# Residual loads, next-sweep x loads and output stores move from the GpSimd queue to the Activation queue; the adapter gathers run ahead on GpSimd

A Trainium2 kernel in raw Bass, reviewed for correctness before it was run.

## The reference

~~~python
import numpy as np
import jax
import jax.numpy as jnp
def _softmax(x, axis=-1):
    return jax.nn.softmax(x, axis=axis)
def _gelu(x):
    return jax.nn.gelu(x, approximate=True)
def _silu(x):
    return jax.nn.silu(x)
def _sigmoid(x):
    return jax.nn.sigmoid(x)
def _layernorm(x, axis=-1, eps=1e-05):
    m = jnp.mean(x, axis=axis, keepdims=True)
    v = jnp.var(x, axis=axis, keepdims=True)
    return (x - m) / jnp.sqrt(v + eps)
def _scatter_add(tgt, idx, src, axis=0):
    return tgt.at[idx].add(src)
def _segment_sum(src, seg, n):
    return jax.ops.segment_sum(src, seg, n)
kernel_name = 'mk_cond_resid_d2_seqx_r4_2b70ec'
def setup_inputs(seed: int=0):
    np.random.seed(seed)
    _w = jnp.asarray
    def _rec_inputs():
        import jax
        import jax.numpy as jnp
        _rk = jax.random.key(seed)
        x = -0.0003929 + 0.9999 * jax.random.normal(jax.random.fold_in(_rk, 1), (32, 64, 1024), jnp.float32)
        _lenS = 64 - jax.random.randint(jax.random.fold_in(_rk, 7), (32,), 0, max(1, 64 // 4) + 1, jnp.int32)
        _lenS2 = 64 - jax.random.randint(jax.random.fold_in(_rk, 8), (32,), 0, max(1, 64 // 4) + 1, jnp.int32)
        itok_B_8_3872 = jax.random.randint(jax.random.fold_in(_rk, 11), (32,), 8, 3873, jnp.int32)
        itok_B_2_6 = jax.random.randint(jax.random.fold_in(_rk, 12), (32,), 2, 7, jnp.int32)
        return (x, itok_B_8_3872, itok_B_2_6)
    x, itok_B_8_3872, itok_B_2_6 = _rec_inputs()
    def _L0_cond_setup():
        import math
        import jax, jax.numpy as jnp
        import numpy as np
        H, N, B, L = (64, 64, 16, 1024)
        DT_MIN, DT_MAX = (0.001, 0.1)
        def _get_kernel(log_dt, C, log_A_real, A_imag, length):
            Cc = C[..., 0] + 1j * C[..., 1]
            dt = jnp.exp(log_dt)
            A = -jnp.exp(log_A_real) + 1j * A_imag
            dtA = A * dt[:, None]
            P = dtA[:, :, None] * jnp.arange(length, dtype=jnp.float32)
            Cs = Cc * (jnp.exp(dtA) - 1.0) / A
            K = 2.0 * jnp.einsum('hn,hnl->hl', Cs, jnp.exp(P)).real
            return K
        key = jax.random.key(seed)
        ks = jax.random.split(key, 6)
        u = jax.random.normal(ks[0], (B, H, L), dtype=jnp.float32)
        length = jax.random.randint(ks[1], (B,), 0, L)
        log_dt = jax.random.uniform(ks[2], (H,), dtype=jnp.float32) * (math.log(DT_MAX) - math.log(DT_MIN)) + math.log(DT_MIN)
        C = jax.random.normal(ks[3], (H, N, 2), dtype=jnp.float32)
        log_A_real = jnp.log(0.5 * jnp.ones((H, N), dtype=jnp.float32))
        A_imag = math.pi * jnp.broadcast_to(jnp.arange(N, dtype=jnp.float32), (H, N))
        D = jax.random.normal(ks[4], (H,), dtype=jnp.float32)
        return {'u': u, 'length': length, 'log_dt': log_dt, 'C': C, 'log_A_real': log_A_real, 'A_imag': A_imag, 'D': D}
    _L0_cond_all = _L0_cond_setup()
    _L0_cond_in = {k: v for k, v in _L0_cond_all.items() if k in ('log_dt', 'C', 'log_A_real', 'A_imag', 'D')}
    del _L0_cond_all
    def _L1_cond_setup():
        import jax, jax.numpy as jnp
        import numpy as np
        B, N, H, F = (4, 128, 1024, 2752)
        L, R, RANK = (1, 16, 16)
        SCALE = 0.5
        key = jax.random.key(seed)
        ks = jax.random.split(key, 12)
        nrm = lambda k, shape, fan: jax.random.normal(k, shape, jnp.float32) * fan ** (-0.5)
        inp = {'x': jax.random.normal(ks[0], (B, N, H), jnp.float32), 'W_gate': nrm(ks[1], (F, H), H), 'W_up': nrm(ks[2], (F, H), H), 'W_down': nrm(ks[3], (H, F), F), 'A_gate': nrm(ks[4], (L, R, RANK, H), H), 'B_gate': nrm(ks[5], (L, R, F, RANK), RANK), 'A_up': nrm(ks[6], (L, R, RANK, H), H), 'B_up': nrm(ks[7], (L, R, F, RANK), RANK), 'A_down': nrm(ks[8], (L, R, RANK, F), F), 'B_down': nrm(ks[9], (L, R, H, RANK), RANK), 'lora_indices': jax.random.randint(ks[10], (B,), 0, R), 'layer_idx': 0}
        return inp
    _L1_cond_all = _L1_cond_setup()
    _L1_cond_in = {k: v for k, v in _L1_cond_all.items() if k in ('W_gate', 'W_up', 'W_down', 'A_gate', 'B_gate', 'A_up', 'B_up', 'A_down', 'B_down')}
    del _L1_cond_all
    return {'x': x, 'itok_B_8_3872': itok_B_8_3872, 'itok_B_2_6': itok_B_2_6, 'L0_cond_log_dt': _L0_cond_in['log_dt'], 'L0_cond_C': _L0_cond_in['C'], 'L0_cond_log_A_real': _L0_cond_in['log_A_real'], 'L0_cond_A_imag': _L0_cond_in['A_imag'], 'L0_cond_D': _L0_cond_in['D'], 'L1_cond_W_gate': _L1_cond_in['W_gate'], 'L1_cond_W_up': _L1_cond_in['W_up'], 'L1_cond_W_down': _L1_cond_in['W_down'], 'L1_cond_A_gate': _L1_cond_in['A_gate'], 'L1_cond_B_gate': _L1_cond_in['B_gate'], 'L1_cond_A_up': _L1_cond_in['A_up'], 'L1_cond_B_up': _L1_cond_in['B_up'], 'L1_cond_A_down': _L1_cond_in['A_down'], 'L1_cond_B_down': _L1_cond_in['B_down']}
def reference(x, itok_B_8_3872, itok_B_2_6, L0_cond_log_dt, L0_cond_C, L0_cond_log_A_real, L0_cond_A_imag, L0_cond_D, L1_cond_W_gate, L1_cond_W_up, L1_cond_W_down, L1_cond_A_gate, L1_cond_B_gate, L1_cond_A_up, L1_cond_B_up, L1_cond_A_down, L1_cond_B_down):
    import jax
    import jax.numpy as jnp
    def _L0_cond_ref(u, length, log_dt, C, log_A_real, A_imag, D):
        import math
        import jax, jax.numpy as jnp
        import numpy as np
        H, N, B, L = (64, 64, 16, 1024)
        DT_MIN, DT_MAX = (0.001, 0.1)
        def _get_kernel(log_dt, C, log_A_real, A_imag, length):
            Cc = C[..., 0] + 1j * C[..., 1]
            dt = jnp.exp(log_dt)
            A = -jnp.exp(log_A_real) + 1j * A_imag
            dtA = A * dt[:, None]
            P = dtA[:, :, None] * jnp.arange(length, dtype=jnp.float32)
            Cs = Cc * (jnp.exp(dtA) - 1.0) / A
            K = 2.0 * jnp.einsum('hn,hnl->hl', Cs, jnp.exp(P)).real
            return K
        Bq, Hq, Lq = u.shape
        mask = (jnp.arange(Lq) < length[:, None]).astype(u.dtype)
        u_m = u * mask[:, None, :]
        kernel = _get_kernel(log_dt, C, log_A_real, A_imag, Lq)
        n = 2 * Lq
        k_f = jnp.fft.rfft(kernel, n=n)
        u_f = jnp.fft.rfft(u_m, n=n)
        y = jnp.fft.irfft(u_f * k_f, n=n)[..., :Lq]
        y = y + u_m * D[:, None]
        return y * mask[:, None, :]
    def _L1_cond_ref(x, W_gate, W_up, W_down, A_gate, B_gate, A_up, B_up, A_down, B_down, lora_indices, layer_idx):
        import jax, jax.numpy as jnp
        import numpy as np
        B, N, H, F = (4, 128, 1024, 2752)
        L, R, RANK = (1, 16, 16)
        SCALE = 0.5
        def lora_add(base, inp, A, B):
            Ab = A[layer_idx][lora_indices]
            Bb = B[layer_idx][lora_indices]
            t = jnp.einsum('bri,bni->bnr', Ab, inp)
            return base + jnp.einsum('bor,bnr->bno', Bb, t) * SCALE
        gate = lora_add(jnp.einsum('bnh,fh->bnf', x, W_gate), x, A_gate, B_gate)
        up = lora_add(jnp.einsum('bnh,fh->bnf', x, W_up), x, A_up, B_up)
        act = jax.nn.silu(gate) * up
        down = lora_add(jnp.einsum('bnf,hf->bnh', act, W_down), act, A_down, B_down)
        return down
    x = x + _L0_cond_ref(x, itok_B_8_3872, L0_cond_log_dt, L0_cond_C, L0_cond_log_A_real, L0_cond_A_imag, L0_cond_D)
    x = x + _L1_cond_ref(x, L1_cond_W_gate, L1_cond_W_up, L1_cond_W_down, L1_cond_A_gate, L1_cond_B_gate, L1_cond_A_up, L1_cond_B_up, L1_cond_A_down, L1_cond_B_down, itok_B_2_6, 0)
    return x
_drawn_inputs = setup_inputs
def setup_inputs(seed=0):
    import zlib
    import numpy as np
    out = dict(_drawn_inputs(seed))
    spreads = {'L0_cond_log_A_real': (-0.6931471824645996, 0.2)}
    factors = {}
    for name, (base, spread) in spreads.items():
        noise = np.random.default_rng([zlib.crc32(name.encode()), seed]).standard_normal(out[name].shape)
        drawn = base * np.exp(spread * noise) if base else spread * noise
        out[name] = jnp.asarray(drawn.astype(out[name].dtype))
    for name, factor in factors.items():
        out[name] = (out[name] * factor).astype(out[name].dtype)
    return out
~~~

## The kernel before

This version passed the check below.

Parts that the change does not touch are left out, as marked.

~~~python
from contextlib import ExitStack
import numpy as np
import concourse.bass as bass
from concourse import mybir
F32 = mybir.dt.float32
F32R = mybir.dt.float32r
I32 = mybir.dt.int32
ALU = mybir.AluOpType
ACT = mybir.ActivationFunctionType
P = 128
B, H, L = 32, 64, 1024
F = 2752
R, RANK = 16, 16
C = L // P
G = 8
BG = B // G
SW = 4
T = B * H // SW
HB = H * BG
FT = F // P
FR = F - FT * P
KT = FT + 1
NS = 64
NA = 32
KPAD = P + L
HG = 8
NG = H // HG
NTT = 4
NCV = 4
GU0 = 3
TD0 = GU0 + 2 * FT
DN0 = TD0 + 3
UNITS = DN0 + 3 * C
NSLOT = 3
UW = 10
assert UNITS % NSLOT == 0 and GU0 % NSLOT == 0 and (2 * FT) % 6 == 0
GUT = C + 1
TDT = (8, 8, 6)
DNT = (8, 8, 7)
EV_TG, EV_TU, EV_L, EV_GU, EV_TD, EV_Y = 0, 1, 2, 3, 3 + FT, 5 + FT
EVS = EV_Y + C
HIS = 4 + FT
SIL = 2 + FT
GATHERS = 17
ACS = 1 + FT
CA, CB, CPOS, CMASK, CPH, CAL, CBE, CNAL = 0, 32, 64, 72, 80, 81, 82, 83
NC_ = 84
MAGIC = 12582912.0
TWO_PI = 6.283185307179586
PI_A = 6.28125
PI_B = 1014 / 2 ** 19
PI_C = TWO_PI - PI_A - PI_B
LN_A = 0.693359375
LN_B = 0.6931471805599453 - LN_A
SIN_SCALE = float(np.nextafter(np.float32(TWO_PI), np.float32(0)))
def build(nc, xt_d, xn_d, idx_d, len_d, par_d, cst_d, wgu_d, wl_d, bgu_d, wd_d, wdl_d, bd_d,
          ag_d, au_d, ad_d, out_d):
    k_d = nc.dram_tensor("k_pad", [H, KPAD], F32, kind="Internal")
    x1_d = nc.dram_tensor("x1_keep", [P, G, C, HB], F32, kind="Internal").ap()
    bgs_d = nc.dram_tensor("bgu_sel", [SW, FT + 1, P, 2 * P], F32, kind="Internal").ap()
    bds_d = nc.dram_tensor("bd_sel", [SW, C, P, 2, P], F32, kind="Internal").ap()
    ags_d = nc.dram_tensor("a_gate_sel", [SW, P, C * P], F32, kind="Internal").ap()
    aus_d = nc.dram_tensor("a_up_sel", [SW, P, C * P], F32, kind="Internal").ap()
    ads_d = nc.dram_tensor("a_down_sel", [SW, P, KT * P], F32, kind="Internal").ap()
    k_ap = k_d.ap()
    with ExitStack() as ctx:
        START = (nc.sbuf_base + 31) // 32 * 32
        ARENA = 206 * 1024
        ctx.enter_context(nc.sbuf_tensor("arena", [P, ARENA], mybir.dt.uint8))
        class Region:
            def __init__(self, start):
                self.at = start
            def take(self, name, shape, dt=F32):
                t = nc.alloc_sbuf_tensor_at(name, [P, *shape], dt, offset=self.at)
                self.at += (int(np.prod(shape)) * 4 + 31) // 32 * 32
                assert self.at <= START + ARENA, (name, self.at)
                return t
        common = Region(START)
        raw = common.take("raw", [NSLOT, UW * P])
# ... lines 80 to 93 left out
        zero = a.take("zero", [P])
        sm = {n: a.take("sm_" + n, [2 * H if n in ("z", "ek", "er", "ep", "es") else H]) for n in (
            "z", "ek", "er", "ep", "es", "dre", "dim", "r", "rc", "v", "kk", "cs", "sn", "ed", "er1", "ei",
            "nr", "ni", "u1", "u2", "u3", "u4", "ar", "den", "c1", "c2")}
# ... lines 98 to 106 left out
        actlo = b.take("actlo", [KT, T], F32R)
        b.at = max(b.at, split_at)
        xhi = b.take("xhi", [C, T], F32R)
        xlo = b.take("xlo", [C, T], F32R)
# ... lines 111 to 114 left out
        atmp = b.take("atmp", [3, T])
        xstage = b.take("xstage", [2, T])
        xres = b.take("xres", [2, T])
        ostage = b.take("ostage", [2, T])
        ps = [ctx.enter_context(nc.psum_tensor(f"ps{i}", [P, 512], F32)) for i in range(8)]
        def sem(name):
            return ctx.enter_context(nc.semaphore(name))
# ... lines 122 to 139 left out
        s_x1 = sem("s_x1")
        s_x1st = sem("s_x1st")
        s_bg = sem("s_bg")
        s_al = sem("s_al")
        s_acp = sem("s_acp")
        s_ast = sem("s_ast")
# ... lines 146 to 148 left out
        s_unit = sem("s_unit")
        s_ev = sem("s_ev")
        s_hi = sem("s_hi")
        s_sil = sem("s_sil")
        s_t = sem("s_t")
        s_act = sem("s_act")
        s_xhi = sem("s_xhi")
        s_xlo = sem("s_xlo")
        s_xst = [sem(f"s_xst{i}") for i in range(2)]
        s_xres = [sem(f"s_xres{i}") for i in range(2)]
        s_out = [sem(f"s_out{i}") for i in range(2)]
        block = ctx.enter_context(nc.Block())
        @block.sync
        def _(sp):
            sp.dma_start(idx[0:1, 0:B], idx_d).then_inc(s_idx, 16)
            sp.dma_start(cst[:, :], cst_d).then_inc(s_in, 16)
            sp.dma_start(par[:, :, :], par_d).then_inc(s_in, 16)
            sp.dma_start(leni[:, :], bass.AP(tensor=len_d.tensor, offset=0, ap=[[0, P], [1, B]])).then_inc(s_in, 16)
            for g in range(0, G, 2):
                sp.dma_start(xt[:, g:g + 2], xt_d[:, g:g + 2]).then_inc(s_xt, 16)
# ... lines 169 to 171 left out
            def toeplitz(h, slot):
                src = bass.AP(tensor=k_d, offset=h * KPAD + 1, ap=[[1, P], [1, L]])
                sp.dma_start(tt[:, slot, :], src).then_inc(s_tt[slot], 16)
            def residual(q, slot):
                sp.dma_start(xn[:, slot, :, :], xn_d[q]).then_inc(s_xn[slot], 16)
            sp.wait_ge(s_kst, 16)
            for h in range(HG):
# ... lines 179 to 181 left out
                if h % NTT == 0:
                    residual(h // NTT, h // NTT)
            with sp.Fori(1, NG) as g:
                sp.wait_ge(s_kst, 16 * (g + 1))
                for i in range(HG):
# ... lines 187 to 191 left out
            def load(j, m, first, second, n0):
                slot = m % NSLOT
                if n0 is not None:
                    sp.wait_ge(s_wlo, n0 - NSLOT + 1)
                for dst, src in (first, second):
                    sp.dma_start(raw[:, slot, dst[0] * P:dst[1] * P], src).then_inc(s_raw[slot], 16)
            def head_units(j, n0):
                sp.wait_ge(s_bg, 16 * GATHERS * (j + 1))
                for m, src in ((0, ags_d), (1, aus_d)):
                    load(j, m, ((0, 4), src[j, :, 0:4 * P]), ((4, 8), src[j, :, 4 * P:8 * P]),
                         None if n0 is None else n0 + m)
                load(j, 2, ((0, 8), wl_d), ((8, 10), bgs_d[j, FT]), None if n0 is None else n0 + 2)
            def body_units(j):
                n0 = UNITS * j
                with sp.Fori(0, FT // 3) as t:
                    for q in range(6):
                        half = q % 2
# ... lines 209 to 213 left out
                for u, k in enumerate(TDT):
                    load(j, TD0 + u, ((0, 4), ads_d[j, :, k0 * P:(k0 + 4) * P]),
                         ((4, k), ads_d[j, :, (k0 + 4) * P:(k0 + k) * P]), n0 + TD0 + u)
                    k0 += k
                with sp.Fori(0, C) as c:
                    for u in range(3):
                        n = n0 + DN0 + 3 * c + u
                        if u < 2:
                            load(j, DN0 + u, ((0, 4), wd_d[c, :, u * 8 * P:(u * 8 + 4) * P]),
                                 ((4, 8), wd_d[c, :, (u * 8 + 4) * P:(u + 1) * 8 * P]), n)
                        else:
                            load(j, DN0 + u, ((0, 5), wd_d[c, :, 16 * P:21 * P]),
                                 ((5, 7), bds_d[j, c].rearrange("p g n -> p (g n)")), n)
            sp.wait_ge(s_ast, 16 * 3 * SW)
            head_units(0, None)
            with sp.Fori(0, SW - 1) as j:
                body_units(j)
                head_units(j + 1, UNITS * (j + 1))
            body_units(SW - 1)
        @block.gpsimd
        def _(pool):
            pool.memset(zero[:, :], 0.0).then_inc(s_zero, 1)
            pool.wait_ge(s_idx, 16)
            pool.wait_ge(s_xt, 16 * 4)
            def gather_b(j):
                pool.dma_start(bds_d[j, :, 0:FR, :, :], wdl_d).then_inc(s_bg, 16)
                for b8 in range(8):
                    r = pool.value_load(idx[0:1, bass.ds(8 * j + b8, 1)], min_val=0, max_val=R - 1)
                    pool.dma_start(bgs_d[j, :, b8 * RANK:(b8 + 1) * RANK, :], bgu_d[r]).then_inc(s_bg, 16)
                    p0 = FR + (b8 % BG) * RANK
                    pool.dma_start(bds_d[j, :, p0:p0 + RANK, b8 // BG, :], bd_d[r]).then_inc(s_bg, 16)
            gather_b(0)
            for m, (src, dst, kt) in enumerate(((ag_d, ags_d, C), (au_d, aus_d, C), (ad_d, ads_d, KT))):
                if m:
                    pool.wait_ge(s_ast, 16 * SW * m)
                pool.dma_start(a_all[:, 0:kt, :], src).then_inc(s_al, 16)
                pool.wait_ge(s_al, 16 * (m + 1))
                with pool.Fori(0, SW) as j:
                    pool.wait_ge(s_ast, 16 * (SW * m + j))
                    sel = a_sel[:, 0:kt * P].rearrange("p (k n) -> p k n", n=P)
                    for b8 in range(8):
                        r = pool.value_load(idx[0:1, bass.ds(8 * j + b8, 1)], min_val=0, max_val=R - 1)
                        pool.tensor_copy(sel[:, :, b8 * RANK:(b8 + 1) * RANK],
                                         a_all[:, 0:kt, bass.ds(r * RANK, RANK)]).then_inc(s_acp, 1)
                    pool.wait_ge(s_acp, 8 * (SW * m + j + 1))
                    pool.dma_start(dst[j], a_sel[:, 0:kt * P]).then_inc(s_ast, 16)
            pool.wait_ge(s_ast, 16 * 3 * SW)
            pool.wait_ge(s_x1, H)
            for j in range(SW):
                pool.dma_start(x1_d[:, 2 * j:2 * j + 2],
                               xt[:, 2 * j:2 * j + 2].rearrange("p g c h b -> p g c (h b)")).then_inc(s_x1st, 16)
            pool.wait_ge(s_x1st, 16 * SW)
            def x1_chunk(j, c):
                return x1_d[:, bass.ds(2 * j, 2), c, :]
            def store(j, c):
                pool.wait_ge(s_ev, EVS * j + EV_Y + c + 1)
                pool.dma_start(out_d[:, bass.ds(2 * j, 2), c, :],
                               ostage[:, c % 2, :].rearrange("p (g n) -> p g n", g=2)).then_inc(s_out[c % 2], 16)
            def sweep(j, last):
                for c in range(C):
                    pool.wait_ge(s_ev, EVS * j + (EV_Y + c - 1 if c >= 2 else 0))
                    pool.dma_start(xres[:, c % 2, :].rearrange("p (g n) -> p g n", g=2),
                                   x1_chunk(j, c)).then_inc(s_xres[c % 2], 16)
                    if not last:
                        pool.wait_ge(s_xlo, C * (j + 1) + max(c - 1, 0))
                        pool.dma_start(xstage[:, c % 2, :].rearrange("p (g n) -> p g n", g=2),
                                       x1_chunk(j + 1, c)).then_inc(s_xst[c % 2], 16)
                    if c:
                        store(j, c - 1)
                store(j, C - 1)
            with pool.Fori(0, SW - 1) as j:
                gather_b(j + 1)
                sweep(j, False)
            sweep(SW - 1, True)
            for i in range(2):
                pool.wait_ge(s_out[i], 16 * SW * C // 2)
        @block.tensor
        def _(pe):
            def k_group(g):
                pe.wait_ge(s_tab, g + 1)
                for i in range(HG):
                    last = nc.tensor.matmul(ps[7][0:NA, i * NA:(i + 1) * NA], tb["gg"][:, i, :], tb["e2"][:, i, :],
                                            start=True, stop=True)
                last.then_inc(s_kmm, 1)
            def conv(h, slot, wait, first=False):
                pe.wait_ge(s_tt[slot], wait)
                if not first:
                    pe.wait_ge(s_cev, h - NCV + 1)
                for d in range(C):
                    mov = xt[:, :, 0:C - d, h, :].rearrange("p g c b -> p c g b")
                    last = nc.tensor.matmul(ps[slot][:, d * B:C * B], tt[:, slot, d * P:(d + 1) * P], mov,
                                            start=(d == 0), stop=(d == C - 1), skip_group_check=True)
                last.then_inc(s_conv, 1)
            k_group(0)
            k_group(1)
            pe.wait_ge(s_xt, 16 * 4)
            for h in range(NTT):
                conv(h, h, 16, first=True)
            for h in range(NTT, HG):
                conv(h, h % NTT, 32)
            k_group(2)
            with pe.Fori(1, NG - 2) as g:
                for i in range(HG):
                    conv(HG * g + i, i % NTT, 16 * (2 * g + i // NTT + 1))
                k_group(g + 2)
            for g in (NG - 2, NG - 1):
                for i in range(HG):
                    conv(HG * g + i, i % NTT, 16 * (2 * g + i // NTT + 1))
            def passes(out, slot, k, hi, lo, start, stop, rows=P):
                w_hi = whi[0:rows, slot, k * P:(k + 1) * P]
                w_lo = wlo[0:rows, slot, k * P:(k + 1) * P]
                nc.tensor.matmul(out, w_hi, hi, start=start, stop=False, skip_group_check=True)
                nc.tensor.matmul(out, w_hi, lo, start=False, stop=False, skip_group_check=True)
                return nc.tensor.matmul(out, w_lo, hi, start=False, stop=stop, skip_group_check=True)
            def x_tiles(bank, slot, stop):
                for k in range(C):
                    last = passes(ps[bank][:, :], slot, k, xhi[:, k, :], xlo[:, k, :], k == 0, stop and k == C - 1)
                return last
            def sweep(j):
                n0 = UNITS * j
                for m in range(2):
                    pe.wait_ge(s_wlo, n0 + m + 1)
                    for k in range(C):
                        if m == 0:
                            pe.wait_ge(s_xlo, C * j + k + 1)
                        last = passes(ps[m][:, :], m, k, xhi[:, k, :], xlo[:, k, :], k == 0, k == C - 1)
                    last.then_inc(s_unit, 1)
                pe.wait_ge(s_wlo, n0 + 3)
                x_tiles(2, 2, False)
                pe.wait_ge(s_t, 3 * j + 2)
                passes(ps[2][:, :], 2, 8, tghi[:, 0, :], tglo[:, 0, :], False, False)
                passes(ps[2][:, :], 2, 9, tghi[:, 1, :], tglo[:, 1, :], False, True).then_inc(s_unit, 1)
                with pe.Fori(0, FT // 3) as t:
                    for q in range(6):
                        bank, slot = (GU0 + q) % 6, q % NSLOT
                        pe.wait_ge(s_wlo, n0 + GU0 + 6 * t + q + 1)
                        if q % 2 == 0:
                            pe.wait_ge(s_ev, EVS * j + 3 * t + q // 2 + 1)
                        x_tiles(bank, slot, False)
                        passes(ps[bank][:, :], slot, C, tghi[:, q % 2, :], tglo[:, q % 2, :],
                               False, True).then_inc(s_unit, 1)
                k0 = 0
                for u, kt in enumerate(TDT):
                    pe.wait_ge(s_wlo, n0 + TD0 + u + 1)
                    pe.wait_ge(s_act, ACS * j + min(k0 + kt + 1, ACS))
                    for k in range(kt):
                        kk, rows = k0 + k, P if k0 + k < FT else FR
                        last = passes(ps[6][:, :], u, k, acthi[0:rows, kk, :], actlo[0:rows, kk, :],
                                      kk == 0, kk == FT, rows)
                    last.then_inc(s_unit, 1)
                    k0 += kt
                def output(c, bank):
                    for u, kt in enumerate(DNT):
                        pe.wait_ge(s_wlo, n0 + DN0 + 3 * c + u + 1)
                        if u == 0:
                            pe.wait_ge(s_ev, EVS * j + EV_Y + c - 1)
                        for k in range(min(kt, FT - 8 * u)):
                            last = passes(ps[bank][:, :], u, k, acthi[:, 8 * u + k, :], actlo[:, 8 * u + k, :],
                                          u + k == 0, False)
                        if u == 2:
                            pe.wait_ge(s_t, 3 * j + 3)
                            for g in range(2):
                                cols = slice(g * HB, (g + 1) * HB)
                                last = passes(ps[bank][:, cols], u, 5 + g, acthi[:, FT, cols], actlo[:, FT, cols],
                                              False, True)
                        last.then_inc(s_unit, 1)
                with pe.Fori(0, C // 2) as c2:
                    output(2 * c2, 7)
                    output(2 * c2 + 1, 6)
            with pe.Fori(0, SW) as j:
                sweep(j)
        @block.scalar
        def _(act):
            act.wait_ge(s_small, 1)
            nc.scalar.activation(sm["sn"][:, :], sm["r"][:, :], ACT.Sin, scale=SIN_SCALE).then_inc(s_smallA, 1)
            nc.scalar.activation(sm["cs"][:, :], sm["rc"][:, :], ACT.Sin, scale=SIN_SCALE).then_inc(s_smallA, 1)
            def tables(g):
                act.wait_ge(s_arg, g + 1)
                nc.scalar.activation(tb["m1"][:], tb["q1"][:], ACT.Exp).then_inc(s_trig, 1)
                nc.scalar.activation(tb["m2"][:], tb["q2"][:], ACT.Exp).then_inc(s_trig, 1)
                nc.scalar.activation(tb["s1"][:], tb["f"][:], ACT.Sin, scale=SIN_SCALE).then_inc(s_trig, 1)
                nc.scalar.activation(tb["co1"][:], tb["fc"][:], ACT.Sin, scale=SIN_SCALE).then_inc(s_trig, 1)
                nc.scalar.activation(tb["s2"][:], tb["f3"][:], ACT.Sin, scale=SIN_SCALE).then_inc(s_trig, 1)
                act.wait_ge(s_ksb, g + 1)
                dst = k_ap[bass.ds(HG * g, HG), P:KPAD].rearrange("h (a b) -> a h b", b=NA)
                act.dma_start(dst, ksb[0:NA, :, :]).then_inc(s_kst, 16)
                act.wait_ge(s_kst, 16 * (g + 1))
            with act.Fori(0, NG) as g:
                tables(g)
            def split_hi(unit, m, cols, first=False):
                loads, n = unit
                slot = m % NSLOT
                act.wait_ge(s_raw[slot], loads)
                if not first:
                    act.wait_ge(s_unit, n - NSLOT + 1)
                nc.scalar.activation(whi[:, slot, 0:cols * P], raw[:, slot, 0:cols * P], ACT.Copy).then_inc(s_whi, 1)
            def unit(j, m, t=0):
                return (UNITS // NSLOT * 32 * j + 32 * (m // NSLOT + 1) + 64 * t, UNITS * j + m + 6 * t)
            def t_hi(j, e):
                act.wait_ge(s_ev, EVS * j + e + 1)
                nc.scalar.activation(tghi[:, e, :], atmp[:, e, :], ACT.Copy).then_inc(s_hi, 1)
            def act_hi(j, ev, k, slot, rows=P):
                act.wait_ge(s_ev, ev + 1)
                nc.scalar.activation(acthi[0:rows, bass.ds(k, 1), :].rearrange("p a n -> p (a n)"),
                                     atmp[0:rows, slot, :], ACT.Copy).then_inc(s_hi, 1)
            def x_hi(c, src):
                nc.scalar.activation(xhi[:, c, :], src, ACT.Copy).then_inc(s_xhi, 1)
            def steps_gu(j, t, look):
                for q in range(6):
                    m = GU0 + 1 + q
                    look(m + 2, t)
                    act.wait_ge(s_unit, UNITS * j + m + 6 * t)
                    i3, bank = q // 2, (GU0 + q) % 6
                    if q % 2 == 0:
                        nc.scalar.activation(sg[:, i3, :], ps[bank][:, :], ACT.Silu).then_inc(s_sil, 1)
                    else:
                        act_hi(j, EVS * j + EV_GU + 3 * t + i3, 3 * t + i3, i3)
            def sweep(j, last):
                def look(m, t=0):
                    if m < UNITS:
                        cols = (GUT if m < TD0 else TDT[m - TD0] if m < DN0 else DNT[(m - DN0) % 3])
                        cols = UW if m == 2 else C if m < 2 else cols
                        split_hi(unit(j, m, t), m, cols)
                    elif not last:
                        split_hi(unit(j + 1, m - UNITS), m, C)
                look(2)
                act.wait_ge(s_unit, UNITS * j + 1)
                look(3)
                t_hi(j, 0)
                look(4)
                t_hi(j, 1)
                look(5)
                act.wait_ge(s_unit, UNITS * j + 3)
                nc.scalar.activation(sg[0:FR, 2, :], ps[2][0:FR, :], ACT.Silu).then_inc(s_sil, 1)
                nc.scalar.activation(upc[0:FR, :], ps[2][FR:P, :], ACT.Copy).then_inc(s_sil, 1)
                act.wait_ge(s_x1st, 16 * SW)
                act_hi(j, EVS * j + EV_L, FT, 2, FR)
                with act.Fori(0, FT // 3 - 1) as t:
                    steps_gu(j, t, look)
                steps_gu(j, FT // 3 - 1, lambda m, t: look(m + 6 * t))
                for m in (46, 47, 48):
                    look(m + 2)
                act.wait_ge(s_ev, EVS * j + EV_TD + 2)
                nc.scalar.activation(acthi[FR:P, FT, :], atmp[FR:P, 0, :], ACT.Copy).then_inc(s_hi, 1)
                for c in range(C):
                    if not last:
                        act.wait_ge(s_xst[c % 2], 16 * (C // 2) * j + 16 * (c // 2 + 1))
                        x_hi(c, xstage[:, c % 2, :])
                    for m in range(DN0 + 3 * c + 1, DN0 + 3 * c + 4):
                        if m + 2 < UNITS + 2:
                            look(m + 2)
            act.wait_ge(s_x1, H)
            act.wait_ge(s_ast, 16 * 3 * SW)
            for c in range(C):
                x_hi(c, xt[:, 0:2, c, :, :].rearrange("p g h b -> p g (h b)"))
                if c < 2:
                    split_hi(unit(0, c), c, C, first=True)
            with act.Fori(0, SW - 1) as j:
                sweep(j, False)
            sweep(SW - 1, True)
        @block.vector
        def _(dve):
            V = nc.vector
            count = [0]
            def link(ins):
                count[0] += 1
                ins.then_inc(s_chain, 1)
                dve.wait_ge(s_chain, count[0])
            dve.wait_ge(s_in, 16 * 3)
            def exp(dst, z, n):
                k, r, p, s = (sm[x][:, 0:n] for x in ("ek", "er", "ep", "es"))
                link(V.tensor_scalar(p, z, 88.0, -87.0, ALU.min, ALU.max))
                link(V.tensor_scalar(k, p, 1.4426950408889634, MAGIC, ALU.mult, ALU.add))
                link(V.tensor_scalar(k, k, MAGIC, None, ALU.subtract))
                link(V.scalar_tensor_tensor(r, k, -LN_A, p, ALU.mult, ALU.add))
                link(V.scalar_tensor_tensor(r, k, -LN_B, r, ALU.mult, ALU.add))
                link(V.tensor_scalar(p, r, 1.0 / 5040, 1.0 / 720, ALU.mult, ALU.add))
                for f in (120, 24, 6, 2, 1):
                    link(V.tensor_tensor(p, p, r, ALU.mult))
                    link(V.tensor_scalar(p, p, 1.0 / f, None, ALU.add))
                link(V.tensor_tensor(p, p, r, ALU.mult))
                link(V.tensor_scalar(p, p, 1.0, None, ALU.add))
                link(V.tensor_scalar(s, k, 127.0, None, ALU.add))
                link(V.tensor_copy(eki[:, 0:n], s))
                link(V.tensor_scalar(eki[:, 0:n], eki[:, 0:n], 23, None, ALU.logical_shift_left))
                link(V.tensor_tensor(dst, p, eki[:, 0:n].bitcast(F32), ALU.mult))
            dt, are = sm["z"][:, 0:H], sm["z"][:, H:2 * H]
            exp(sm["z"][:, :], par[:, 0:2, :].rearrange("p a h -> p (a h)"), 2 * H)
            link(V.tensor_scalar(sm["ar"][:], are, -1.0, None, ALU.mult))
            link(V.tensor_tensor(sm["dre"][:], sm["ar"][:], dt, ALU.mult))
            link(V.tensor_tensor(sm["dim"][:], par[:, 2, :], dt, ALU.mult))
            kk, v, r, rc = (sm[x][:] for x in ("kk", "v", "r", "rc"))
            link(V.tensor_scalar(kk, sm["dim"][:], 1.0 / TWO_PI, MAGIC, ALU.mult, ALU.add))
            link(V.tensor_scalar(kk, kk, MAGIC, None, ALU.subtract))
            link(V.scalar_tensor_tensor(v, kk, -PI_A, sm["dim"][:], ALU.mult, ALU.add))
            link(V.scalar_tensor_tensor(v, kk, -PI_B, v, ALU.mult, ALU.add))
            link(V.scalar_tensor_tensor(v, kk, -PI_C, v, ALU.mult, ALU.add))
            link(V.tensor_scalar(v, v, 1.0 / TWO_PI, None, ALU.mult))
            link(V.tensor_scalar(kk, v, MAGIC, MAGIC, ALU.add, ALU.subtract))
            link(V.tensor_tensor(r, v, kk, ALU.subtract))
            link(V.tensor_scalar(v, r, 0.25, None, ALU.add))
            link(V.tensor_scalar(kk, v, MAGIC, MAGIC, ALU.add, ALU.subtract))
            V.tensor_tensor(rc, v, kk, ALU.subtract).then_inc(s_small, 1)
            exp(sm["ed"][:], sm["dre"][:], H)
            dve.wait_ge(s_smallA, 2)
# ... lines 519 to 547 left out
            def over_steps(x, g):
                return x[:, bass.ds(HG * g, HG)].unsqueeze(2).broadcast_to([P, HG, NA])
            def over_heads(col):
                return cst[:, col:col + NA].unsqueeze(1).broadcast_to([P, HG, NA])
            STEPS = 18
            def tables(g, wait_prev):
# ... lines 554 to 577 left out
            def k_out(g, wait_store):
# ... lines 579 to 584 left out
                dst = ksb[0:1, :, 0:1].rearrange("p h b -> p (h b)")
                V.tensor_tensor(dst, dst, par[0:1, 5, bass.ds(HG * g, HG)], ALU.add).then_inc(s_ksb, 1)
            def evacuate(h, slot, quad, loads):
                tmp = ctmp[:, slot % 2, :]
# ... lines 589 to 595 left out
                V.tensor_tensor(x, xn[:, quad, slot, :].rearrange("p (c g b) -> p c g b", c=C, g=G),
                                tmp.rearrange("p (c g b) -> p c g b", c=C, g=G), ALU.add).then_inc(s_x1, 1)
            tables(0, False)
            k_out(0, False)
            tables(1, True)
            k_out(1, True)
            dve.wait_ge(s_xt, 16 * 4)
            with dve.Fori(0, NG - 2) as g:
                for i in range(NTT):
                    evacuate(HG * g + i, i, 0, 16 * (g + 1))
                tables(g + 2, True)
                for i in range(NTT, HG):
                    evacuate(HG * g + i, i % NTT, 1, 16 * (g + 1))
                k_out(g + 2, True)
            with dve.Fori(NG - 2, NG) as g:
                for i in range(HG):
                    evacuate(HG * g + i, i % NTT, i // NTT, 16 * (g + 1))
# ... lines 613 to 617 left out
            def x_lo(n, c, src):
                dve.wait_ge(s_xhi, n)
                V.tensor_tensor(xlo[:, c, :], src, xhi[:, c, :].bitcast(F32), ALU.subtract).then_inc(s_xlo, 1)
            lmask = cst[:, CMASK:CMASK + 8].rearrange("p (g b) -> p g b", g=2)
            def evac_t(j, m):
                dve.wait_ge(s_unit, UNITS * j + m + 1)
                for g in range(2):
                    cols = slice(g * HB, (g + 1) * HB)
                    ins = V.tensor_tensor(atmp[:, m, cols].rearrange("p (h b) -> p h b", b=BG),
                                          ps[m][:, cols].rearrange("p (h b) -> p h b", b=BG),
                                          lmask[:, g:g + 1, :].broadcast_to([P, H, BG]), ALU.mult)
                ins.then_inc(s_ev, 1)
                dve.wait_ge(s_hi, HIS * j + m + 1)
                V.tensor_tensor(tglo[:, m, :], atmp[:, m, :], tghi[:, m, :].bitcast(F32),
                                ALU.subtract).then_inc(s_t, 1)
            def act_lo(hi_count, k, slot, rows=P):
                dve.wait_ge(s_hi, hi_count)
                one = bass.ds(k, 1)
                V.tensor_tensor(actlo[0:rows, one, :].rearrange("p a n -> p (a n)"), atmp[0:rows, slot, :],
                                acthi[0:rows, one, :].rearrange("p a n -> p (a n)").bitcast(F32),
                                ALU.subtract).then_inc(s_act, 1)
            def steps_gu(j, t, look):
                for q in range(6):
                    m = GU0 + 1 + q
                    look(m + 2, t)
                    if q % 2:
                        i3, bank = q // 2, (GU0 + q) % 6
                        dve.wait_ge(s_unit, UNITS * j + m + 6 * t)
                        dve.wait_ge(s_sil, SIL * j + 2 + 3 * t + i3 + 1)
                        V.tensor_tensor(atmp[:, i3, :], sg[:, i3, :], ps[bank][:, :], ALU.mult).then_inc(s_ev, 1)
                        act_lo(HIS * j + 3 + 3 * t + i3 + 1, 3 * t + i3, i3)
            def sweep(j, last):
                def look(m, t=0):
                    if m < UNITS:
                        cols = (GUT if m < TD0 else TDT[m - TD0] if m < DN0 else DNT[(m - DN0) % 3])
                        cols = UW if m == 2 else C if m < 2 else cols
                        split_lo(UNITS * j + m + 6 * t, m, cols)
                    elif not last:
                        split_lo(UNITS * j + m, m, C)
                look(2)
                look(3)
                evac_t(j, 0)
                look(4)
                evac_t(j, 1)
                look(5)
                dve.wait_ge(s_sil, SIL * j + 2)
                V.tensor_tensor(atmp[0:FR, 2, :], sg[0:FR, 2, :], upc[0:FR, :], ALU.mult).then_inc(s_ev, 1)
                act_lo(HIS * j + 3, FT, 2, FR)
                with dve.Fori(0, FT // 3 - 1) as t:
                    steps_gu(j, t, look)
                steps_gu(j, FT // 3 - 1, lambda m, t: look(m + 6 * t))
                for m in (46, 47, 48):
                    look(m + 2)
                dve.wait_ge(s_unit, UNITS * j + DN0)
                for g in range(2):
                    rows, cols = slice(g * FR, (g + 1) * FR), slice(g * HB, (g + 1) * HB)
                    V.tensor_tensor(atmp[FR:P, 0, cols].rearrange("p (h b) -> p h b", b=BG),
                                    ps[6][rows, cols].rearrange("p (h b) -> p h b", b=BG),
                                    lmask[rows, g:g + 1, :].broadcast_to([FR, H, BG]), ALU.mult).then_inc(s_ev, 1)
                dve.wait_ge(s_hi, HIS * j + HIS)
                V.tensor_tensor(actlo[FR:P, FT, :], atmp[FR:P, 0, :], acthi[FR:P, FT, :].bitcast(F32),
                                ALU.subtract).then_inc(s_t, 1)
                for c in range(C):
                    if not last:
                        x_lo(C * (j + 1) + c + 1, c, xstage[:, c % 2, :])
                    for m in range(DN0 + 3 * c + 1, DN0 + 3 * c + 4):
                        if m + 2 < UNITS + 2:
                            look(m + 2)
                    dve.wait_ge(s_unit, UNITS * j + DN0 + 3 * c + 3)
                    dve.wait_ge(s_xres[c % 2], 16 * (C // 2) * j + 16 * (c // 2 + 1))
                    dve.wait_ge(s_out[c % 2], 16 * (C // 2) * j + 16 * (c // 2))
                    V.tensor_tensor(ostage[:, c % 2, :], ps[7 - c % 2][:, :], xres[:, c % 2, :],
                                    ALU.add).then_inc(s_ev, 1)
            dve.wait_ge(s_x1, H)
            for c in range(C):
                x_lo(c + 1, c, xt[:, 0:2, c, :, :].rearrange("p g h b -> p g (h b)"))
                if c < 2:
                    split_lo(c, c, C)
            with dve.Fori(0, SW - 1) as j:
                sweep(j, False)
            sweep(SW - 1, True)
def constants():
    p = np.arange(P)
# ... lines 701 to 708 left out
    cst[:, CNAL] = -cst[:, CAL]
    return cst
def layouts(x, itok_B_8_3872, itok_B_2_6, L0_cond_log_dt, L0_cond_C, L0_cond_log_A_real, L0_cond_A_imag,
            L0_cond_D, L1_cond_W_gate, L1_cond_W_up, L1_cond_W_down, L1_cond_A_gate, L1_cond_B_gate,
# ... lines 713 to 726 left out
    FW = FT * P
# ... lines 728 to 751 left out
    a["ad"] = ad
    return a
ORDER = ("xt", "xn", "idx", "len", "par", "cst", "wgu", "wl", "bgu", "wd", "wdl", "bd", "ag", "au", "ad")
def program(arrays):
    import concourse.bacc as bacc
    nc = bacc.Bacc("TRN2", target_bir_lowering=False, num_devices=1)
    args = [nc.dram_tensor(n, arrays[n].shape, mybir.dt.from_np(arrays[n].dtype), kind="ExternalInput").ap()
            for n in ORDER]
    out = nc.dram_tensor("out", (P, G, C, HB), F32, kind="ExternalOutput").ap()
    build(nc, *args, out)
    return nc
def kernel(**inputs):
    from concourse.bass_utils import run_bass_kernel_spmd
# ... lines 765 to 767 left out
    y = r.results[0]["out"].reshape(P, G, C, H, BG)
    return np.ascontiguousarray(y.transpose(1, 4, 3, 2, 0)).reshape(B, H, L)
~~~

## The change

The change takes the per-chunk traffic of the gated-MLP sweeps (residual reads, next-sweep x reads, output stores) off the GpSimd software DMA queue and issues it from the Activation engine's hardware DMA queue. GpSimd is left with the adapter selection: after spilling x1 it gathers sweeps 1 to 3 back to back into their own DRAM slices. On the Activation engine the new DMAs are interleaved with the weight splitting, so each wait falls where its event is about to be ready. The final wait for the stores moves along with them.

~~~diff
--- before.py
+++ after.py
@@ -255,39 +255,17 @@
                         r = pool.value_load(idx[0:1, bass.ds(8 * j + b8, 1)], min_val=0, max_val=R - 1)
                         pool.tensor_copy(sel[:, :, b8 * RANK:(b8 + 1) * RANK],
                                          a_all[:, 0:kt, bass.ds(r * RANK, RANK)]).then_inc(s_acp, 1)
                     pool.wait_ge(s_acp, 8 * (SW * m + j + 1))
+                    pool.wait_ge(s_al, 16 * (m + 1))
                     pool.dma_start(dst[j], a_sel[:, 0:kt * P]).then_inc(s_ast, 16)
             pool.wait_ge(s_ast, 16 * 3 * SW)
             pool.wait_ge(s_x1, H)
             for j in range(SW):
                 pool.dma_start(x1_d[:, 2 * j:2 * j + 2],
                                xt[:, 2 * j:2 * j + 2].rearrange("p g c h b -> p g c (h b)")).then_inc(s_x1st, 16)
-            pool.wait_ge(s_x1st, 16 * SW)
-            def x1_chunk(j, c):
-                return x1_d[:, bass.ds(2 * j, 2), c, :]
-            def store(j, c):
-                pool.wait_ge(s_ev, EVS * j + EV_Y + c + 1)
-                pool.dma_start(out_d[:, bass.ds(2 * j, 2), c, :],
-                               ostage[:, c % 2, :].rearrange("p (g n) -> p g n", g=2)).then_inc(s_out[c % 2], 16)
-            def sweep(j, last):
-                for c in range(C):
-                    pool.wait_ge(s_ev, EVS * j + (EV_Y + c - 1 if c >= 2 else 0))
-                    pool.dma_start(xres[:, c % 2, :].rearrange("p (g n) -> p g n", g=2),
-                                   x1_chunk(j, c)).then_inc(s_xres[c % 2], 16)
-                    if not last:
-                        pool.wait_ge(s_xlo, C * (j + 1) + max(c - 1, 0))
-                        pool.dma_start(xstage[:, c % 2, :].rearrange("p (g n) -> p g n", g=2),
-                                       x1_chunk(j + 1, c)).then_inc(s_xst[c % 2], 16)
-                    if c:
-                        store(j, c - 1)
-                store(j, C - 1)
-            with pool.Fori(0, SW - 1) as j:
-                gather_b(j + 1)
-                sweep(j, False)
-            sweep(SW - 1, True)
-            for i in range(2):
-                pool.wait_ge(s_out[i], 16 * SW * C // 2)
+            with pool.Fori(1, SW) as j:
+                gather_b(j)
         @block.tensor
         def _(pe):
             def k_group(g):
                 pe.wait_ge(s_tab, g + 1)
@@ -417,8 +395,22 @@
                 nc.scalar.activation(acthi[0:rows, bass.ds(k, 1), :].rearrange("p a n -> p (a n)"),
                                      atmp[0:rows, slot, :], ACT.Copy).then_inc(s_hi, 1)
             def x_hi(c, src):
                 nc.scalar.activation(xhi[:, c, :], src, ACT.Copy).then_inc(s_xhi, 1)
+            def x1_chunk(j, c):
+                return x1_d[:, bass.ds(2 * j, 2), c, :]
+            def by_group(tile):
+                return tile.rearrange("p (g n) -> p g n", g=2)
+            def residual_in(j, c):
+                act.wait_ge(s_ev, EVS * j + (EV_Y + c - 1 if c >= 2 else 0))
+                act.dma_start(by_group(xres[:, c % 2, :]), x1_chunk(j, c)).then_inc(s_xres[c % 2], 16)
+            def next_x_in(j, c):
+                act.wait_ge(s_xlo, C * (j + 1) + max(c - 1, 0))
+                act.dma_start(by_group(xstage[:, c % 2, :]), x1_chunk(j + 1, c)).then_inc(s_xst[c % 2], 16)
+            def store(j, c):
+                act.wait_ge(s_ev, EVS * j + EV_Y + c + 1)
+                act.dma_start(out_d[:, bass.ds(2 * j, 2), c, :],
+                              by_group(ostage[:, c % 2, :])).then_inc(s_out[c % 2], 16)
             def steps_gu(j, t, look):
                 for q in range(6):
                     m = GU0 + 1 + q
                     look(m + 2, t)
@@ -454,15 +446,26 @@
                 for m in (46, 47, 48):
                     look(m + 2)
                 act.wait_ge(s_ev, EVS * j + EV_TD + 2)
                 nc.scalar.activation(acthi[FR:P, FT, :], atmp[FR:P, 0, :], ACT.Copy).then_inc(s_hi, 1)
+                for c in range(2):
+                    residual_in(j, c)
+                    if not last:
+                        next_x_in(j, c)
                 for c in range(C):
+                    look(DN0 + 3 * c + 3)
+                    if c:
+                        store(j, c - 1)
+                    if c and c + 1 < C:
+                        residual_in(j, c + 1)
+                        if not last:
+                            next_x_in(j, c + 1)
                     if not last:
                         act.wait_ge(s_xst[c % 2], 16 * (C // 2) * j + 16 * (c // 2 + 1))
                         x_hi(c, xstage[:, c % 2, :])
-                    for m in range(DN0 + 3 * c + 1, DN0 + 3 * c + 4):
-                        if m + 2 < UNITS + 2:
-                            look(m + 2)
+                    for m in range(DN0 + 3 * c + 4, min(DN0 + 3 * c + 6, UNITS + 2)):
+                        look(m)
+                store(j, C - 1)
             act.wait_ge(s_x1, H)
             act.wait_ge(s_ast, 16 * 3 * SW)
             for c in range(C):
                 x_hi(c, xt[:, 0:2, c, :, :].rearrange("p g h b -> p g (h b)"))
@@ -470,8 +473,10 @@
                     split_hi(unit(0, c), c, C, first=True)
             with act.Fori(0, SW - 1) as j:
                 sweep(j, False)
             sweep(SW - 1, True)
+            for i in range(2):
+                act.wait_ge(s_out[i], 16 * SW * C // 2)
         @block.vector
         def _(dve):
             V = nc.vector
             count = [0]
~~~

## The check

The check is the build for the chip, then a run in the instruction-level simulator with its race detector on. The run must end, and the outputs must be finite and agree with the reference within bounds. The ways it can end:

A. it passes
B. a data race: two accesses to the same memory (SBUF, PSUM or DRAM) that nothing orders, a PSUM bank conflict among them
C. a semaphore race: a wait that different increments can meet, or an increment or clear that is not ordered with a wait and can change what the wait sees
D. deadlock or hang: instructions wait on each other for ever, whether the build finds the cycle, the simulator stops, or the run times out
E. NaN or inf turns up in an output or on the way
F. wrong values: finite, but they differ from the reference by more than the check allows
G. a read of memory that was never written or still holds another tile's data, or an access out of bounds
H. the build refuses the kernel: no space, an operand or instruction that the hardware rules do not allow, or a check of the builder such as low-precision accumulation
I. the chip stops the program with an error

## The review, before the run

Constants: FT=21, TD0=45, DN0=48, UNITS=72, EV_TD=24, EV_Y=26, EVS=34.

**Activation order and deadlock.** This is the largest rearrangement.
- In chunk c, ACT runs `look(DN0 + 3 * c + 3)`, `store(j, c - 1)`, the loads for c+1, `x_hi(c)`, then two more looks.
- The first look needs `s_unit` ≥ DN0+3c+1, the first unit of output c. PE needs `s_wlo` for that unit, which DVE split in chunk c-1, and `s_ev` for output c-2. Neither needs ACT's chunk c.
- `store(j, c - 1)` needs DVE's evacuation c-1. That needs x_hi(c-1), the looks through DN0+3c+2, xres(c-1), and the store of c-3. ACT issued all of these earlier.
- `residual_in(j, c + 1)` waits for EV_Y+c, the same evacuation. `next_x_in(j, c + 1)` waits for `s_xlo` ≥ 8(j+1)+c, which DVE reached in chunk c-1.
- For c=0, `x_hi(0)` now follows `look(51)`. That look needs unit 48, whose weights were split before the loop.
- The trailing `store(j, C - 1)` needs looks 72 and 73 and x_hi(7), all issued before it. No cycle was found.

**Look coverage.** Each chunk still covers DN0+3c+3 to +5. At c=7 it covers 72 and 73, clipped by `min(..., UNITS + 2)`, so `s_whi` counts are unchanged.

**xres.** The DMA for c≥2 waits for the evacuation of c-2. For c=0 and 1 the wait is EVS·j, the whole previous sweep. DVE's threshold 64j+16(c//2+1) matches four loads per parity per sweep.

**xstage.** Reuse waits for `x_lo(c-2)`, which itself waited for `s_xhi`, so both readers have finished. The `s_xst` counts match over sweeps 0 to 2.

**ostage.** The store waits for EV_Y+c+1, and DVE waits on `s_out` before rewriting. Final total: 16 stores per parity × 16 = 256, equal to `16 * SW * C // 2`.

**In-flight sharing.** `s_xres`, `s_xst` and `s_out` each have at most one DMA outstanding per parity.

**x1_d and overlaid SBUF.** GpSimd no longer waits for `s_x1st`, but ACT runs `act.wait_ge(s_x1st, 16 * SW)` in every sweep before these loads. It also waits for `s_x1` and `s_ast` before the first sweep. The added `s_al` wait before the a_sel DMA repeats one already made.

**DMA legality.** The tiles are fp32 on both sides, with no cast, transpose or accumulate, so the Activation queue may carry them. ACT already issued a register-addressed DMA for the k table.

**Gathers: the least trusted place.**
- `with pool.Fori(1, SW) as j: gather_b(j)` covers the right j values. Each writes its own `bgs_d[j]` and `bds_d[j]`, so nothing is overwritten.
- The semaphore is weaker. SP waits for `16 * GATHERS * (j + 1)`, that is 272, 544, 816 and 1088, on the single `s_bg`.
- Previously gather 2 was issued only after `store(0, 7)`. That follows DVE's split of unit 73, and hence SP's wait for 544.
- Now 51 DMAs go out with no wait between groups. If completions mix across DMAs, 544 could be reached with part of gather 1 outstanding. The Trainium skill page "DMA: Bandwidth & Descriptors" warns of this for DMAs in flight on one semaphore.
- The passing version already had an unordered instance. Gather 1 followed only `s_x1st`, which nothing ties to SP's wait for 272, and GpSimd never waited for gather 0.
- All increments come from DMAs issued in order on one queue. A checker that treats that queue as ordered accepts 544 as the first 34 DMAs. A checker that treats each completion as independent, judged when the wait runs, would now object.
- In time, the gathers should land well before SP asks for 544 at the end of sweep 0, so stale data is unlikely in the run.

**Numerics and PSUM.** Arithmetic, banks and evacuation order are unchanged. Register pressure on ACT rises slightly from the dynamic addresses.

Chances: A 0.52, B 0.05, C 0.31, D 0.05, E 0.01, F 0.01, G 0.01, H 0.03, I 0.01.

Forecast: A

## The result

The version failed with a semaphore race.

~~~text
SemaphoreRace: SP (I-4964) waits for semaphore $124 s_bg >= 544, which can be met by Pool (I-1454) (incremented it to 288), Pool (I-1478) (incremented it to 304), Pool (I-1487) (incremented it to 320), Pool (I-1511) (incremented it to 336), Pool (I-1520) (incremented it to 352), Pool (I-1544) (incremented it to 368), Pool (I-1553) (incremented it to 384), Pool (I-1577) (incremented it to 400), Pool (I-1586) (incremented it to 416), Pool (I-1610) (incremented it to 432), Pool (I-1619) (incremented it to 448), Pool (I-1643) (incremented it to 464), Pool (I-1652) (incremented it to 480), Pool (I-1676) (incremented it to 496), Pool (I-1685) (incremented it to 512), Pool (I-1709) (incremented it to 528), Pool (I-1718) (incremented it to 544) and also by Pool (I-1454) (incremented it to 832), Pool (I-1478) (incremented it to 848), Pool (I-1487) (incremented it to 864), Pool (I-1511) (incremented it to 880), Pool (I-1520) (incremented it to 896), Pool (I-1544) (incremented it to 912), Pool (I-1553) (incremented it to 928), Pool (I-1577) (incremented it to 944), Pool (I-1586) (incremented it to 960), Pool (I-1610) (incremented it to 976), Pool (I-1619) (incremented it to 992), Pool (I-1643) (incremented it to 1008), Pool (I-1652) (incremented it to 1024), Pool (I-1676) (incremented it to [cut]
~~~

## The repair

A later version passed the same check. Against the failing version:

~~~diff
--- before.py
+++ after.py
@@ -258,18 +258,20 @@
                     pool.wait_ge(s_acp, 8 * (SW * m + j + 1))
                     pool.wait_ge(s_al, 16 * (m + 1))
                     pool.dma_start(dst[j], a_sel[:, 0:kt * P]).then_inc(s_ast, 16)
             pool.wait_ge(s_ast, 16 * 3 * SW)
             pool.wait_ge(s_x1, H)
             for j in range(SW):
                 pool.dma_start(x1_d[:, 2 * j:2 * j + 2],
                                xt[:, 2 * j:2 * j + 2].rearrange("p g c h b -> p g c (h b)")).then_inc(s_x1st, 16)
             with pool.Fori(1, SW) as j:
+                pool.wait_ge(s_bg, 16 * GATHERS * j)
+                pool.wait_ge(s_x1st, 16 * SW)
                 gather_b(j)
         @block.tensor
         def _(pe):
             def k_group(g):
                 pe.wait_ge(s_tab, g + 1)
                 for i in range(HG):
                     last = nc.tensor.matmul(ps[7][0:NA, i * NA:(i + 1) * NA], tb["gg"][:, i, :], tb["e2"][:, i, :],
                                             start=True, stop=True)
                 last.then_inc(s_kmm, 1)
~~~

## Why

The fault is in the rewritten tail of the GpSimd program:

`with pool.Fori(1, SW) as j:`
`gather_b(j)`

Each `gather_b` issues 17 DMAs, and each adds 16 to the one semaphore `s_bg`. A group is therefore worth 272, and `GATHERS = 17` agrees. `gather_b(0)`, issued earlier, takes the count from 0 to 272. Trip j=1 covers 288 to 544, j=2 covers 560 to 816, and j=3 covers 832 to 1088.

SP waits once per sweep, in `head_units`: `sp.wait_ge(s_bg, 16 * GATHERS * (j + 1))`. For sweep 1 that is 544, the wait in the message. It is meant to say that groups 0 and 1 have landed, because SP then loads from `bgs_d[1]` and later from `bds_d[1]`.

In the failing loop GpSimd waits for nothing between trips, so up to 51 DMAs on one semaphore can be in flight. A count of 544 can then include increments of a later group while part of group 1 is still missing.

The tool says this directly. It lists 17 instructions taking `s_bg` from 288 to 544, which is trip j=1. Then it lists the same instructions taking it to 832 and on. I-1454, the first of the group, reaches 288 in trip 1, 560 in trip 2 and 832 in trip 3, so the second list is trip 3.

Before the change the groups were kept apart by accident of place. `sweep(j, False)` stood between `gather_b(j + 1)` and the next trip. Its final `store(j, C - 1)` waited for the last evacuation of the sweep. That evacuation follows DVE's split of units 72 and 73, which SP loads only after its own `s_bg` wait. (The body of `split_lo` is left out above.) Moving the sweep traffic to the Activation engine took this spacing away and put nothing in its place.

The printed part of the message does not name the wait for 272. Groups 0 and 1 are separated by `pool.wait_ge(s_ast, 16 * 3 * SW)`, a wait on DMAs issued from GpSimd after `gather_b(0)`. That this is why the version before the change passed with that pair is an inference.

In the repair, `pool.wait_ge(s_bg, 16 * GATHERS * j)` removes the fault. It holds trip 1 until 272, trip 2 until 544 and trip 3 until 816. No increment beyond a threshold can be issued until every increment below it has arrived, so `s_bg >= 544` once more means that all 34 DMAs have landed. This is a cure, not a way to quiet the check. GpSimd may still run ahead of SP and raise the count past 544 before SP waits. The passing run shows that the tool accepts such increments when they follow the full count.

The added `pool.wait_ge(s_x1st, 16 * SW)` has a constant threshold. Once met it separates no trip from the next, so it cannot cure the reported pair. The repair with the `s_bg` line alone is not run. The moved residual, x and store DMAs and the extra `s_al` wait are unchanged by the repair and have no part in the message, except that the move took away the old spacing.

The evidence leaves some points open. The printed part of the message shows no increments from 560 to 816, and its end is cut. Why trip 3 appears there and trip 2 does not is not settled.

## On a chip

It could do harm on a chip: the Trainium skill page "DMA: Bandwidth & Descriptors" says that with DMAs in flight on one semaphore, early engine completions of a later DMA can fill the count before an earlier one has landed, as observed on trn2. SP could then load `bgs_d[1]` or `bds_d[1]` before the gather has finished, giving wrong adapter weights without an error. By the code the gathers may start once `s_x1` reaches H, the count that the Activation and Vector engines also await before sweep 0, and SP waits for 544 after it has issued sweep 0's loads, so this looks rare in time; it was not run on a chip.

## The review in hindsight

The review found the exact lines, the thresholds and the mechanism. It wrote "Now 51 DMAs go out with no wait between groups", cited the hazard, gave C 0.31, and then forecast A.

The step that went wrong is "The passing version already had an unordered instance." It took gathers 0 and 1 as a pair of the same kind that the check had let pass, because "GpSimd never waited for gather 0". GpSimd had no direct wait on `s_bg`, but it did wait on later DMAs from its own queue: `pool.wait_ge(s_ast, 16 * 3 * SW)`, and before the change also `pool.wait_ge(s_x1st, 16 * SW)`. The skill page on DMA says that software-generated DMAs post on all 16 engines, and that each engine's increment lands after its earlier writes. A full count there therefore covers gather 0. No wait of any kind stands between trips of the new loop, so the precedent did not apply.

The review's remark on time, "the gathers should land well before SP asks for 544", bears on stale data in the run and not on this check: a semaphore race is about what is ordered, not about what is likely. Its own account of the old order, in which gather 2 followed SP's wait for 544, showed that the change had deleted an ordering edge, and nothing in the diff replaced it.

## What to carry to other kernels

When work is moved off an engine, list the waits that left with it and ask which DMA groups they kept apart, even when their stated purpose was something else. For a semaphore counted up by several groups of DMAs and waited for at the count of one group, check that the issuing engine is ordered after the full count of that group, by its own wait or through other waits, before it issues the next; distinct destinations do not help. Before taking an existing pair as proof that a pattern is accepted, look for other waits that order it indirectly. Here those were waits on later DMAs of the GpSimd queue; on the SP and Activation queues a later DMA's full count may say nothing about an earlier DMA's other engines.
